# A change to a kernel

A Trainium2 kernel in raw Bass. Each change is traced through the code before it is run; then its result is given, and at the end why.

## The inputs

From the reference program:

~~~python
kernel_name = 'mk_prb_d1_jaxref_r8_eb7d6d'
~~~

The reference program's inputs, by name, type and shape:

~~~text
L0_attn_x: float32 [4, 1024, 128]
L0_attn_norm_g: float32 [128]
L0_attn_norm_b: float32 [128]
L0_attn_qw: float32 [128, 128]
L0_attn_kw: float32 [128, 128]
L0_attn_vw: float32 [128, 128]
L0_attn_ow: float32 [128, 128]
L0_attn_ob: float32 [128]
L0_attn_ffn_norm_g: float32 [128]
L0_attn_ffn_norm_b: float32 [128]
L0_attn_w1: float32 [256, 128]
L0_attn_b1: float32 [256]
L0_attn_w2: float32 [128, 256]
L0_attn_b2: float32 [128]
L0_ffn_wqkv: float32 [2, 128, 1536]
L0_ffn_q_scale: float32 [2, 64]
L0_ffn_k_scale: float32 [2, 64]
L0_ffn_wo: float32 [2, 512, 128]
L0_ffn_ln_g: float32 [2, 128]
L0_ffn_ln_b: float32 [2, 128]
L0_ffn_w1: float32 [2, 128, 682]
L0_ffn_b1: float32 [2, 682]
L0_ffn_w2: float32 [2, 341, 128]
L0_ffn_b2: float32 [2, 128]
~~~

## The kernel

This version passes the check below. Parts that the changes do not touch are left out, as marked.

~~~python
from contextlib import ExitStack
import concourse.bass as bass
import numpy as np
from concourse import mybir
F32 = mybir.dt.float32
BF16 = mybir.dt.bfloat16
ALU = mybir.AluOpType
ACT = mybir.ActivationFunctionType
AX = mybir.AxisListType
P = 128
NB = 4
T = 1024
NT = T // P
D = 128
RH, RD = 16, 8
BL = 32
NBL = P // BL
NG = 4
DEPTH = 2
H, DH = 8, 64
INNER = H * DH
WIN = 64
HID = int(D * 4 * 2 / 3)
CHUNKS = [(0, 128), (128, 128), (256, HID - 256)]
NC = len(CHUNKS)
EPS = 1e-5
MASKED = -1e30
C_ID, C_GRP, C_GQ, C_GK, C_BD, C_VM, C_CAUSAL = 0, 128, 256, 384, 512, 640, 768
C_HM = C_CAUSAL + BL
C_GM, C_SD = C_HM + NG, C_HM + 2 * NG
C_END = C_SD + 1
# ... lines 32 to 62 left out
    before = (i[:WIN, None] <= i[None, :WIN])
# ... lines 64 to 71 left out
def need(eng, sem, value):
    if isinstance(value, int) and value <= 0:
        return
    eng.wait_ge(sem, value)
def program(nc, a, out):
    with ExitStack() as ctx:
        def sb(name, shape, dt=F32):
            return ctx.enter_context(nc.sbuf_tensor(name, shape, dt))
        def sem(name):
            return ctx.enter_context(nc.semaphore(name))
# ... lines 82 to 106 left out
        COLS = {"ng": 0, "nb": 1, "ob": 2, "fg": 3, "fb": 4, "b1a": 5, "b2a": 7,
                "lg": 8, "lb": 10, "b2": 12}
        def c(name, k=0):
            return col[:, COLS[name] + k:COLS[name] + k + 1]
        aT = sb("aT", [P, 8, P])
        x = sb("x", [P, NB, NT, D])
        x1T = x[:, :, :, :].rearrange("p b t d -> p b (t d)")
        xnT = sb("xnT", [P, NB, 1 + T])
        x2T = sb("x2T", [P, NB, 1 + T])
        bst = sb("bst", [P, NB, 6])
        mv = sb("mv", [P, NT, NB, 2])
# ... lines 118 to 126 left out
        gsh = [sb(f"gsh{k}", [P, NB]) for k in range(2)]
        hT = sb("hT", [P, NB, P])
        sq = sb("sq", [P, 2 * INNER])
        ss = sb("ss", [P, 2, 2 * H])
# ... lines 131 to 144 left out
        oT = sb("oT", [P, 4, P])
        xr = sb("xr", [P, NB, 1 + P])
        lmv = sb("lmv", [P, NB, 2])
        lbst = sb("lbst", [P, NB, 6])
        lvar = sb("lvar", [P, NB])
        lrs = sb("lrs", [P, NB])
        hn = sb("hn", [P, NB, D])
        hs = hn
        hnT = sb("hnT", [P, NB * P])
        gg = sb("gg", [P, 2, NB * P])
# ... lines 155 to 169 left out
        before = m1[:, 1, :].rearrange("p (u c n) -> p u c n", u=2, c=NBL)
        ayT = m2[:, 1, 0:NB * P]
        afh = xa4[:, :, :, :, :].rearrange("p s c g n -> p s (c g n)")
        att = state
        fin = aqk[:, :, :, :].rearrange("p u g n -> p (u g) n")
        xs = sb("xs", [P, NB, D])
        osb = aqkT[:, :, :, :].rearrange("p u g n -> p (u g) n")
        pQK = ctx.enter_context(nc.psum_tensor("pQK", [P, 1024], F32))
        pV = ctx.enter_context(nc.psum_tensor("pV", [P, 512], F32))
        pT = ctx.enter_context(nc.psum_tensor("pT", [P, 1024], F32))
        pS = ctx.enter_context(nc.psum_tensor("pS", [P, 1024], F32))
        pM = ctx.enter_context(nc.psum_tensor("pM", [P, 512], F32))
        x_ld = [sem(f"x_ld{b}") for b in range(NB)]
        cst_ld, tab_ld, aw_ld, w_ld, gain_ld, col_ld = (
            sem(n) for n in ("cst_ld", "tab_ld", "aw_ld", "w_ld", "gain_ld", "col_ld"))
        memset_done, mask_done = sem("memset_done"), sem("mask_done")
        xst_done, agg_done, st_done, var_done, rstd_done, xn_done, xnt_mm, xnt_ev, cs_done = (
            sem(n) for n in ("xst_done", "agg_done", "st_done", "var_done", "rstd_done", "xn_done", "xnt_mm", "xnt_ev", "cs_done"))
        awt_mm, awt_ev, be_mm, be_done, w1g_done, rope_done = (
            sem(n) for n in ("awt_mm", "awt_ev", "be_mm", "be_done", "w1g_done", "rope_done"))
        gn = [{n: sem(f"gn{k}_{n}") for n in ("agg", "dve", "mm", "var", "rs", "done")} for k in range(2)]
        LS = {n: sem(n) for n in (
            "carried", "v_kept", "h_low", "h_high", "qk_mm", "v_mm", "sq_done", "ss_done", "mul_done", "max_ss", "rn_done", "add_done",
            "qkn_done", "t_mm", "t_ev", "v_ev", "s_mm", "mx_done", "sub_done", "exp_done",
            "pt_mm", "pt_ev", "o_mm", "rec_done", "o_done", "ot_mm", "ot_ev", "wo_mm", "xr_carried", "xr_done", "hs",
            "ln_mm", "ln_bst", "ln_st", "ln_eps", "ln_rs", "hn_done", "hnt_mm", "hnt_ev", "ag_mm", "gelu_done",
            "hf_done", "w2_mm", "x2_done")}
        A = {n: sem(f"a_{n}") for n in (
            "xa", "xa4", "qkv_mm", "sqq", "v", "floor", "rs", "qk", "t_mm", "t_ev", "vx_mm", "vx", "kx", "qx", "st_mm", "sm",
            "kv_mm", "kvm", "before", "y_mm", "yt", "state", "ow_mm", "x1", "cs")}
        G = {n: sem(f"g_{n}") for n in ("xa", "w1_mm", "silu", "w2_mm", "att", "fin", "fin_mm", "xs", "osb", "out")}
        x_steps = a["L0_attn_x"].rearrange("b (t p) d -> t p b d", p=P)
        out_steps = out.rearrange("b (t p) d -> t p b d", p=P)
        block = ctx.enter_context(nc.Block())
        def need_apart(eng, sem, value):
            if isinstance(value, int):
                return need(eng, sem, value)
            register = eng.to_reg(value)
            eng.wait_ge(cst_ld, 32)
            eng.wait_ge(sem, register)
        def step_count(step):
            return NT * step[0] + step[1]
        def count(step, b):
            return NB * step_count(step) + b
        def is_first(step):
            return isinstance(step[1], int) and step[1] == 0
        def is_start(step):
            return step[0] == 0 and is_first(step)
        def at(new, old, k):
            step = new if k >= 0 else old
            return (step, k % NB, count(step, k % NB)) if step else None
        def run_bodies(eng, body, between):
            body((0, 0), None, None)
            body((0, 1), (0, 0), None)
            with eng.Fori(2, NT) as t:
                body((0, t), (0, t - 1), (0, t - 2))
            body((1, 0), (0, NT - 1), (0, NT - 2))
            between()
            body((1, 1), (1, 0), (0, NT - 1))
            with eng.Fori(2, NT) as t:
                body((1, t), (1, t - 1), (1, t - 2))
            body(None, (1, NT - 1), (1, NT - 2))
            body(None, None, (1, NT - 1))
        @block.sync
        def _(sp):
            for b in range(NB):
                sp.dma_start(x[:, b, :, :], a["L0_attn_x"][b].rearrange("(t p) d -> p t d", p=P)).then_inc(x_ld[b], 16)
            sp.dma_start(tab[:, :, :, :], a["k_tab"]).then_inc(tab_ld, 16)
            for l in range(DEPTH):
                sp.dma_start(wqkv[:, l, :], a["L0_ffn_wqkv"][l]).then_inc(w_ld, 16)
                sp.dma_start(wo[:, l, :, :], a["L0_ffn_wo"][l].rearrange("(c p) d -> p c d", p=P)).then_inc(w_ld, 16)
                sp.dma_start(w1[:, l, :], a["L0_ffn_w1"][l]).then_inc(w_ld, 16)
                sp.dma_start(w2[:, l, 0:2, :], a["L0_ffn_w2"][l, 0:2 * P, :].rearrange("(c p) d -> p c d", p=P)).then_inc(w_ld, 16)
                sp.dma_start(w2[0:CHUNKS[2][1], l, 2, :], a["L0_ffn_w2"][l, 2 * P:HID, :]).then_inc(w_ld, 16)
            sp.dma_start(xs[:, :, :], x_steps[0]).then_inc(G["xs"], 16)
            sp.wait_ge(G["osb"], 1)
            sp.dma_start(out_steps[0], osb[:, :, :]).then_inc(G["out"], 16)
            with sp.Fori(1, NT) as t:
                sp.wait_ge(G["out"], 16 * t)
                sp.dma_start(xs[:, :, :], x_steps[t]).then_inc(G["xs"], 16)
                sp.wait_ge(G["osb"], t + 1)
                sp.dma_start(out_steps[t], osb[:, :, :]).then_inc(G["out"], 16)
            sp.wait_ge(G["out"], 16 * NT)
        def pool_slot(eng, new, old, k):
            S = LS
            if new:
                l, t = new
                n = count(new, k)
                src = xnT if l == 0 else x2T
                if k == 0:
                    if l == 1:
                        need_apart(eng, S["x2_done"], t + 1)
                    pool_shift(eng, new, src, 0)
                if k < NB - 1:
                    pool_shift(eng, new, src, k + 1)
                need_apart(eng, S["ss_done"], n + 1)
                eng.tensor_scalar(rn[:, k % 2, :], ss[:, k % 2, :], 1e-24, None, ALU.max).then_inc(S["max_ss"], 1)
                eng.wait_ge(S["max_ss"], n + 1)
                eng.tensor_tensor(rn[:, k % 2, :], rn[:, k % 2, :], half_neg[:, 0:2 * H], ALU.pow).then_inc(S["rn_done"], 1)
            if k == NB - 1 and new and new[0] == 0:
                pool_retention_norm(eng, new[1], 0)
            if old and k == NB - 1:
                ct = step_count(old)
                need_apart(eng, S["ln_st"], NB * ct + NB)
                eng.tensor_scalar(lvar[:, :], lmv[:, :, 1], EPS, None, ALU.add).then_inc(S["ln_eps"], 1)
                eng.wait_ge(S["ln_eps"], ct + 1)
                eng.tensor_tensor(lrs[:, :], lvar[:, :], half_neg[:, 0:NB], ALU.pow).then_inc(S["ln_rs"], 1)
            if new:
                eng.wait_ge(S["mul_done"], 2 * n + 2)
                eng.tensor_tensor(m1[:, k % 2, :], m1[:, k % 2, :], m2[:, k % 2, :], ALU.add).then_inc(S["add_done"], 1)
                eng.wait_ge(S["add_done"], n + 1)
                eng.wait_ge(S["rn_done"], n + 1)
                need(eng, S["t_mm"], n - 1)
                eng.tensor_tensor(qkn[:, k % 2, :].rearrange("p (h d) -> p h d", d=DH),
                                  m1[:, k % 2, :].rearrange("p (h d) -> p h d", d=DH),
                                  rn[:, k % 2, :].unsqueeze(2).broadcast_to([P, 2 * H, DH]),
                                  ALU.mult).then_inc(S["qkn_done"], 1)
            if old and k == 0 and not is_start(old):
                need_apart(eng, S["hs"], 2 * step_count(old))
                if is_first(old):
                    eng.memset(xr[:, :, 0:1], 0.0).then_inc(S["xr_carried"], 1)
                else:
                    eng.tensor_copy(xr[:, :, 0:1], xr[:, :, P:P + 1]).then_inc(S["xr_carried"], 1)
        def pool_shift(eng, step, src, b):
            need_apart(eng, LS["qk_mm"], count(step, b) - 3)
            eng.tensor_copy(hT[0:64, b, :], src[0:64, b, bass.ds(step[1] * P + 1, P)]).then_inc(LS["h_low"], 1)
        def pool_retention_norm(eng, t, b):
            n = 4 * t + b
            need_apart(eng, A["sqq"], 2 * n + 2)
            eng.tensor_scalar(ars[:, b % 2, :], ass[:, b % 2, :], 1e-24, None, ALU.max).then_inc(A["floor"], 1)
            eng.wait_ge(A["floor"], n + 1)
            eng.tensor_tensor(ars[:, b % 2, :], ars[:, b % 2, :], half_neg[:, 0:2], ALU.pow).then_inc(A["rs"], 1)
        def pool_retention(eng, t):
            for b in range(NB):
                pool_mask_qk(eng, t, b)
                if b < NB - 1:
                    pool_retention_norm(eng, t, b + 1)
        def pool_mask_qk(eng, t, b):
            n = 4 * t + b
            shape = [P, NBL, NG, BL]
            eng.wait_ge(A["t_ev"], n + 1)
            need(eng, A["st_mm"], n - 1)
            eng.tensor_tensor(kx[:, b % 2, :, :, :],
                              aqkT[:, b % 2, 1, :].rearrange("p (c n) -> p c n", c=NBL).unsqueeze(2).broadcast_to(shape),
                              place_mask.unsqueeze(1).unsqueeze(3).broadcast_to(shape), ALU.mult).then_inc(A["kx"], 1)
            need(eng, A["y_mm"], n - 1)
            eng.tensor_tensor(qx[:, b % 2, :, :, :],
                              aqkT[:, b % 2, 0, :].rearrange("p (c n) -> p c n", c=NBL).unsqueeze(2).broadcast_to(shape),
                              group_mask.unsqueeze(1).unsqueeze(3).broadcast_to(shape), ALU.mult).then_inc(A["qx"], 1)
        def pool_group_norm(eng, k):
            g = gn[k]
            eng.wait_ge(g["var"], 1)
            eng.tensor_tensor(grs[:, :], gtmp[:, 0, :], half_neg[:, 0:NB], ALU.pow).then_inc(g["rs"], 1)
        @block.gpsimd
        def _(eng):
            eng.memset(half_neg[:, :], -0.5).then_inc(memset_done, 1)
            eng.memset(state[:, :, :], 0.0).then_inc(memset_done, 1)
            eng.memset(xnT[:, :, 0:1], 0.0).then_inc(memset_done, 1)
            eng.memset(x2T[:, :, 0:1], 0.0).then_inc(memset_done, 1)
            for b in range(NB):
                eng.memset(kT[b][:, :, P:P + WIN], 0.0).then_inc(memset_done, 1)
                eng.memset(vmix[b][:, :, 0:DH], 0.0).then_inc(memset_done, 1)
                eng.memset(vown[b][:, :, DH:DH + 1], 1.0).then_inc(memset_done, 1)
                eng.memset(vmix[b][:, :, DH:DH + 1], 1.0).then_inc(memset_done, 1)
            eng.memset(xr[:, :, 0:1], 0.0).then_inc(memset_done, 1)
            eng.wait_ge(memset_done, 5 + 4 * NB)
            eng.wait_ge(st_done, NT)
# ... lines 337 to 340 left out
            eng.wait_ge(tab_ld, 16)
            eng.wait_ge(gain_ld, 16 * 4)
            for l in range(DEPTH):
                for g in range(2):
                    eng.tensor_tensor(rope[l][:, :, g, :], tab[:, :, g, :],
                                      gain[:, l, g, :].unsqueeze(1).broadcast_to([P, NT, DH]),
                                      ALU.mult).then_inc(rope_done, 1)
                    for s in range(2):
                        eng.tensor_tensor(rope[l][:, :, 2 + g, 32 * s:32 * s + 32], tab[:, :, 2 + g, 32 * s:32 * s + 32],
                                          gain[:, l, g, 32 - 32 * s:64 - 32 * s].unsqueeze(1).broadcast_to([P, NT, 32]),
                                          ALU.mult).then_inc(rope_done, 1)
            pool_group_norm(eng, 0)
            def body(new, old, ff):
                for k in range(NB):
                    pool_slot(eng, new, old, k)
                if new and new[0] == 0:
                    pool_retention(eng, new[1])
            run_bodies(eng, body, lambda: pool_group_norm(eng, 1))
        def act_shift(eng, step, b):
            src = xnT if step[0] == 0 else x2T
            need(eng, LS["qk_mm"], count(step, b) - 3)
            eng.activation(hT[64:P, b, :], src[64:P, b, bass.ds(step[1] * P, P)], ACT.Copy).then_inc(LS["h_high"], 1)
        def act_slot(eng, new, old, ff, k):
            S = LS
            if new:
                n = count(new, k)
                if k == 0:
                    if new[0] == 1:
                        eng.wait_ge(S["x2_done"], new[1] + 1)
                    act_shift(eng, new, 0)
                if k < NB - 1:
                    act_shift(eng, new, k + 1)
                if not is_start(new):
                    need(eng, S["o_mm"], n - 3)
                    eng.activation(vmix[k][64:P, :, 0:DH], vown[k][64:P, :, 0:DH], ACT.Copy).then_inc(S["v_kept"], 1)
                    eng.activation(kT[k][:, :, P:P + WIN], kT[k][:, :, WIN:P], ACT.Copy).then_inc(S["carried"], 1)
            turned = at(new, old, k - 2)
            if turned:
                step, b, m = turned
                eng.wait_ge(S["t_mm"], m + 1)
                eng.activation(qT[:, :, :], pT[:, 0:512].rearrange("p (c n) -> p c n", c=4), ACT.Copy).then_inc(S["t_ev"], 1)
                if not is_start(step):
                    eng.wait_ge(S["carried"], m - 3)
                eng.activation(kT[b][:, :, 0:P], pT[:, 512:1024].rearrange("p (c n) -> p c n", c=4), ACT.Copy).then_inc(S["t_ev"], 1)
            if new:
                eng.wait_ge(S["v_mm"], n + 1)
                if not is_start(new):
                    eng.wait_ge(S["v_kept"], n - 3)
                values = pV[:, :].rearrange("p (h d) -> p h d", h=H)
                eng.activation(vown[k][:, :, 0:DH], values, ACT.Copy).then_inc(S["v_ev"], 1)
                eng.activation(vmix[k][0:64, :, 0:DH], values[0:64], ACT.Copy).then_inc(S["v_ev"], 1)
            if k > 0:
                act_output(eng, old, k)
            if ff and ff[0] == 1 and k == 1:
                act_block_ffn(eng, ff[1])
            if ff and k == 0:
                eng.wait_ge(S["hnt_mm"], step_count(ff) + 1)
                eng.activation(hnT[:, :], pM[:, :], ACT.Copy).then_inc(S["hnt_ev"], 1)
            weighted = at(new, old, k - 3)
            if weighted:
                eng.wait_ge(S["pt_mm"], weighted[2] + 1)
                eng.activation(prT[:, :, :], pT[:, :].rearrange("p (h n) -> p h n", h=H), ACT.Copy).then_inc(S["pt_ev"], 1)
            if k == 0:
                if turned:
                    act_exp(eng, b, m)
                if ff:
                    act_gelu(eng, ff)
            if new:
                eng.wait_ge(S["qk_mm"], n + 1)
                need(eng, S["ss_done"], n)
                eng.activation(sq[:, :], pQK[:, :], ACT.Square).then_inc(S["sq_done"], 1)
            if k == 0:
                act_output(eng, old, 0)
            elif turned:
                act_exp(eng, b, m)
            if k == NB - 1 and new and new[0] == 0:
                act_retention_project(eng, new[1], 0)
            if old and k == NB - 1:
                eng.wait_ge(S["xr_done"], count(old, NB - 1) + 1)
                need(eng, S["hnt_mm"], step_count(old))
                eng.activation(hs[0:64, :, :], xr[0:64, :, 1:1 + P], ACT.Copy).then_inc(S["hs"], 1)
                eng.activation(hs[64:P, :, :], xr[64:P, :, 0:P], ACT.Copy).then_inc(S["hs"], 1)
        def act_exp(eng, b, n):
            eng.wait_ge(LS["sub_done"], n + 1)
            eng.activation(pr[:, b % 2, :, :], pr[:, b % 2, :, :], ACT.Exp).then_inc(LS["exp_done"], 1)
        def act_output(eng, step, b):
            if step:
                eng.wait_ge(LS["ot_mm"], count(step, b) + 1)
                eng.activation(oT[:, :, :], pM[:, :].rearrange("p (c n) -> p c n", c=4), ACT.Copy).then_inc(LS["ot_ev"], 1)
        def act_gelu(eng, step):
            S, l, ct = LS, step[0], step_count(step)
            for k, (lo, m) in enumerate(CHUNKS):
                eng.wait_ge(S["ag_mm"], NC * ct + k + 1)
                if k >= 2:
                    eng.wait_ge(S["hf_done"], NC * ct + k - 1)
                pag = pQK if k % 2 == 0 else pT
                eng.activation(gg[0:m, k % 2, :], pag[0:m, 512:1024], ACT.Gelu,
                               bias=b1e[0:m, l, 1, k:k + 1]).then_inc(S["gelu_done"], 1)
        def act_retention_project(eng, t, b):
# ... lines 440 to 443 left out
            eng.activation(xa4[:, b % 2, :, :, :],
                           xa[:, b, :].rearrange("p (c n) -> p c n", c=NBL).unsqueeze(2).broadcast_to(
                               [P, NBL, NG, BL]), ACT.Copy).then_inc(A["xa4"], 1)
            eng.wait_ge(A["qkv_mm"], n + 1)
            need(eng, A["rs"], n - 1)
# ... lines 449 to 452 left out
            need(eng, A["kv_mm"], n - 1)
            eng.activation(av[:, b % 2, :], pV[:, 2 * P:3 * P], ACT.Copy).then_inc(A["v"], 1)
        def act_retention(eng, t):
            for k in range(NB + 1):
                if k < NB:
# ... lines 458 to 460 left out
                    eng.activation(aqkT[:, k % 2, :, :], pS[:, 0:256].rearrange("p (g n) -> p g n", g=2),
                                   ACT.Copy).then_inc(A["t_ev"], 1)
                if k + 1 < NB:
                    act_retention_project(eng, t, k + 1)
                if k > 0:
                    b = k - 1
                    eng.wait_ge(A["y_mm"], 4 * t + b + 1)
                    for g in range(NG):
                        r = slice(BL * g, BL * g + BL)
                        eng.activation(ayT[r, b * P:(b + 1) * P].rearrange("p (c n) -> p c n", c=NBL),
                                       pT[r, 512:1024].rearrange("p (c g n) -> p c g n", c=NBL, g=NG)[:, :, g, :],
                                       ACT.Copy).then_inc(A["yt"], 1)
        def act_block_ffn(eng, t):
            for j in range(2):
                eng.wait_ge(G["w1_mm"], 2 * t + j + 1)
                eng.activation(afh[:, j, :], pQK[:, j * 512:(j + 1) * 512], ACT.Silu, bias=c("b1a", j)).then_inc(G["silu"], 1)
        @block.scalar
        def _(eng):
# ... lines 479 to 484 left out
            def column(name, ap, k=1):
                with nc.allow_non_contiguous_dma(reason="one value per partition"):
                    eng.dma_start(col[:, COLS[name]:COLS[name] + k], ap).then_inc(col_ld, 16)
# ... lines 488 to 502 left out
            for g in range(2):
                eng.wait_ge(awt_mm, g + 1)
                eng.activation(aT[:, 4 * g:4 * g + 4, :], pT[:, 512 * g:512 * g + 512].rearrange("p (k n) -> p k n", k=4),
                               ACT.Copy).then_inc(awt_ev, 1)
            eng.wait_ge(memset_done, 3)
            with eng.Fori(0, NT) as t:
                eng.wait_ge(xnt_mm, t + 1)
                eng.activation(xnT[:, :, bass.ds(t * P + 1, P)], pM[:, :].rearrange("p (b n) -> p b n", b=NB),
                               ACT.Copy).then_inc(xnt_ev, 1)
            eng.wait_ge(memset_done, 5 + 4 * NB)
            eng.wait_ge(be_done, 2)
            eng.wait_ge(col_ld, 16 * 18)
            def body(new, old, ff):
                for k in range(NB):
                    act_slot(eng, new, old, ff, k)
                if new and new[0] == 0:
                    act_retention(eng, new[1])
            run_bodies(eng, body, lambda: None)
        def dve_rotate(eng, step, k, weighted):
            S, (l, t), n = LS, step, count(step, k)
            qk = pQK[:, :].rearrange("p (g h d) -> p g h d", g=2, h=H)
            rot = pQK[:, :].rearrange("p (g h s d) -> p g h s d", g=2, h=H, s=2)[:, :, :, ::-1, :]
            cos = rope[l][:, t, 0:2, :].unsqueeze(2).broadcast_to([P, 2, H, DH])
            sin = rope[l][:, t, 2:4, :].rearrange("p g (s d) -> p g s d", s=2).unsqueeze(2).broadcast_to([P, 2, H, 2, 32])
            eng.wait_ge(S["sq_done"], n + 1)
            need(eng, S["max_ss"], n - 1)
            eng.tensor_reduce(ss[:, k % 2, :], sq[:, :].rearrange("p (h d) -> p h d", d=DH), AX.X,
                              ALU.add).then_inc(S["ss_done"], 1)
            need(eng, S["add_done"], n - 1)
            need(eng, S["qkn_done"], n - 1)
            eng.tensor_tensor(m1[:, k % 2, :].rearrange("p (g h d) -> p g h d", g=2, h=H), qk, cos,
                              ALU.mult).then_inc(S["mul_done"], 1)
            if weighted:
                dve_output(eng, weighted[2])
            eng.tensor_tensor(m2[:, k % 2, :].rearrange("p (g h s d) -> p g h s d", g=2, h=H, s=2), rot, sin,
                              ALU.mult).then_inc(S["mul_done"], 1)
        def dve_scores(eng, b, n):
            S = LS
            eng.wait_ge(S["s_mm"], n + 1)
            sc = pS[:, :].rearrange("p (h n) -> p h n", h=H)
            eng.tensor_reduce(mx[:, :], sc, AX.X, ALU.max).then_inc(S["mx_done"], 1)
            eng.wait_ge(S["mx_done"], n + 1)
            eng.tensor_tensor(pr[:, b % 2, :, :], sc, mx[:, :].unsqueeze(2).broadcast_to([P, H, P]),
                              ALU.subtract).then_inc(S["sub_done"], 1)
        def dve_output(eng, n):
            S = LS
            po = pS[:, :].rearrange("p (g z) -> p g z", g=2)[:, :, 0:4 * (DH + 1)].rearrange("p g (h d) -> p g h d", h=4)
            eng.wait_ge(S["o_mm"], n + 1)
            eng.reciprocal(rec[:, :, :], po[:, :, :, DH]).then_inc(S["rec_done"], 1)
            eng.wait_ge(S["rec_done"], n + 1)
            eng.tensor_tensor(o[:, :].rearrange("p (c g d) -> p g c d", g=2, d=DH), po[:, :, :, 0:DH],
                              rec[:, :, :].unsqueeze(3).broadcast_to([P, 2, 4, DH]), ALU.mult).then_inc(S["o_done"], 1)
        def dve_residual(eng, step, b):
            S, (l, t), n = LS, step, count(step, b)
            src = xnT if l == 0 else x2T
            eng.wait_ge(S["wo_mm"], n + 1)
            if not is_start(step):
                eng.wait_ge(S["xr_carried"], step_count(step))
            eng.tensor_tensor(xr[:, b, 1:1 + P], pM[:, 0:P], src[:, b, bass.ds(t * P + 1, P)],
                              ALU.add).then_inc(S["xr_done"], 1)
        def dve_slot(eng, new, old, ff, k):
            retain = k == NB - 1 and new and new[0] == 0
            if retain:
                dve_retention_in(eng, new[1])
            turned = at(new, old, k - 2)
            if turned:
                dve_scores(eng, turned[1], turned[2])
            if ff and k == 0:
                dve_ln_apply(eng, ff)
                dve_ffn(eng, ff)
            weighted = at(new, old, k - 3)
            if new:
                dve_rotate(eng, new, k, weighted)
            elif weighted:
                dve_output(eng, weighted[2])
            if old:
                dve_residual(eng, old, k)
            if ff and ff[0] == 1:
                (dve_block_in, dve_block_out, dve_final, lambda *_: None)[k](eng, ff[1])
            if retain:
                dve_retention_qk(eng, new[1], 0)
            if old and k == NB - 1:
                dve_ln(eng, old)
        def dve_ln(eng, step):
            S, ct = LS, step_count(step)
            eng.wait_ge(S["ln_mm"], ct + 1)
            for b in range(NB):
                eng.bn_stats(lbst[:, b, :], pM[:, b * D:(b + 1) * D]).then_inc(S["ln_bst"], 1)
            need_apart(eng, S["ln_bst"], NB * ct + NB)
            for b in range(NB):
                eng.bn_aggr(lmv[:, b, :], lbst[:, b, :]).then_inc(S["ln_st"], 1)
        def dve_ln_apply(eng, step):
            S, ct = LS, step_count(step)
            eng.wait_ge(S["ln_rs"], ct + 1)
            for b in range(NB):
                eng.tensor_scalar(hn[:, b, :], pM[:, b * D:(b + 1) * D], lmv[:, b, 0:1], lrs[:, b:b + 1],
                                  ALU.subtract, ALU.mult).then_inc(S["hn_done"], 1)
        def dve_ffn(eng, step):
            S, (l, t), ct = LS, step, step_count(step)
            for k, (lo, m) in enumerate(CHUNKS):
                pag = pQK if k % 2 == 0 else pT
                eng.wait_ge(S["gelu_done"], NC * ct + k + 1)
                eng.scalar_tensor_tensor(out=hf[0:m, k, :], in0=pag[0:m, 0:512], scalar=b1e[0:m, l, 0, k:k + 1],
                                         in1=gg[0:m, k % 2, :], op0=ALU.add, op1=ALU.mult).then_inc(S["hf_done"], 1)
            eng.wait_ge(S["w2_mm"], ct + 1)
            dst = x2T[:, :, bass.ds(t * P + 1, P)] if l == 0 else fin[:, :, :]
            eng.scalar_tensor_tensor(out=dst, in0=pM[:, :].rearrange("p (b n) -> p b n", b=NB), scalar=c("b2", l),
                                     in1=xr[:, :, 1:1 + P], op0=ALU.add, op1=ALU.add).then_inc(S["x2_done"], 1)
        def dve_retention_in(eng, t):
            need(eng, A["qkv_mm"], 4 * t)
            for b in range(NB):
                eng.tensor_scalar(xa[:, b, :], xnT[:, b, bass.ds(t * P + 1, P)], gsc[0][:, b:b + 1], gsh[0][:, b:b + 1],
                                  ALU.mult, ALU.add).then_inc(A["xa"], 1)
        def dve_retention_qk(eng, t, b):
            n = 4 * t + b
            eng.wait_ge(A["rs"], n + 1)
            eng.wait_ge(A["v"], n + 1)
            need(eng, A["kv_mm"], n - 1)
            for g, dec in enumerate((decay_q, decay_k)):
                eng.scalar_tensor_tensor(out=aqk[:, b % 2, g, :], in0=pV[:, g * P:(g + 1) * P],
                                         scalar=ars[:, b % 2, g:g + 1], in1=dec, op0=ALU.mult,
                                         op1=ALU.mult).then_inc(A["qk"], 1)
        def dve_retention(eng, t):
# ... lines 626 to 655 left out
            eng.wait_ge(A["ow_mm"], t + 1)
            eng.scalar_tensor_tensor(out=x1T[:, :, bass.ds(t * P, P)], in0=pS[:, 512:1024].rearrange("p (b n) -> p b n", b=NB),
                                     scalar=c("ob"), in1=xnT[:, :, bass.ds(t * P + 1, P)], op0=ALU.add,
                                     op1=ALU.add).then_inc(A["x1"], 1)
            eng.wait_ge(A["x1"], t + 1)
            for b in range(NB):
                eng.bn_stats(cbst[1][:, b, t, :], x1T[:, b, bass.ds(t * P, P)]).then_inc(A["cs"], 1)
        def dve_block_in(eng, t):
            for b in range(NB):
                eng.tensor_scalar(xa[:, b, :], x1T[:, b, bass.ds(t * P, P)], gsc[1][:, b:b + 1], gsh[1][:, b:b + 1],
                                  ALU.mult, ALU.add).then_inc(G["xa"], 1)
        def dve_block_out(eng, t):
            eng.wait_ge(G["w2_mm"], t + 1)
            eng.scalar_tensor_tensor(out=att[:, :, :], in0=pM[:, :].rearrange("p (b n) -> p b n", b=NB), scalar=c("b2a"),
                                     in1=x1T[:, :, bass.ds(t * P, P)], op0=ALU.add, op1=ALU.add).then_inc(G["att"], 1)
            eng.wait_ge(LS["x2_done"], NT + t + 1)
            eng.wait_ge(G["att"], t + 1)
            eng.tensor_tensor(fin[:, :, :], fin[:, :, :], att[:, :, :], ALU.add).then_inc(G["fin"], 1)
        def dve_final(eng, t):
            eng.wait_ge(G["fin_mm"], t + 1)
            eng.wait_ge(G["xs"], 16 * t + 16)
            eng.tensor_tensor(osb[:, :, :], pM[:, :].rearrange("p (b d) -> p b d", b=NB), xs[:, :, :],
                              ALU.add).then_inc(G["osb"], 1)
        def dve_group_norm(eng, k, gain_col, bias_col):
# ... lines 680 to 684 left out
            def then(ins):
                steps[0] += 1
                ins.then_inc(g["dve"], 1)
                eng.wait_ge(g["dve"], steps[0])
            then(eng.tensor_copy(cst2[:, 0, :], cmv[:, :, 0]))
            then(eng.tensor_tensor(cst2[:, 1, :], cmv[:, :, 0], cmv[:, :, 0], ALU.mult))
# ... lines 691 to 702 left out
        def _(eng):
# ... lines 704 to 716 left out
            def normalize(half):
                for u in range(2):
                    t = 2 * half + u
                    need(eng, xnt_mm, 2 * half)
                    for b in range(NB):
                        eng.tensor_scalar(xn[:, u, b, :], x[:, b, t, :], mv[:, t, b, 0:1], rstd[:, t, b:b + 1],
                                          ALU.subtract, ALU.mult).then_inc(xn_done, 1)
# ... lines 724 to 726 left out
            with eng.Fori(0, NT) as t:
                eng.wait_ge(xnt_ev, t + 1)
                for b in range(NB):
                    eng.bn_stats(cbst[0][:, b, t, :], xnT[:, b, bass.ds(t * P + 1, P)]).then_inc(cs_done, 1)
            eng.wait_ge(cs_done, NB * NT)
            eng.wait_ge(w_ld, 16 * 5 * DEPTH)
# ... lines 733 to 742 left out
            def body(new, old, ff):
                for k in range(NB):
                    dve_slot(eng, new, old, ff, k)
                if new and new[0] == 0:
                    dve_retention(eng, new[1])
            def between():
                eng.wait_ge(A["cs"], NB * NT)
                dve_group_norm(eng, 1, c("fg"), c("fb"))
            run_bodies(eng, body, between)
        def pe_turn(eng, b, n):
            S = LS
            eng.wait_ge(S["qkn_done"], n + 1)
            need(eng, S["t_ev"], 2 * n)
            need(eng, S["pt_ev"], n - 1)
            for j in range(8):
                mm = eng.transpose(pT[:, j * P:(j + 1) * P], qkn[:, b % 2, j * P:(j + 1) * P], ident)
            mm.then_inc(S["t_mm"], 1)
        def pe_scores(eng, step, b, n):
            S = LS
# ... lines 762 to 764 left out
            if b == 2:
                eng.wait_ge(A["x1"], step[1] + 1 if step[0] == 0 else NT)
            mask = mask16[:, 0 if is_first(step) else 1, :].unsqueeze(1).broadcast_to([P, 4, P])
            for g in range(2):
                eng.matmul(pS[:, g * 512:(g + 1) * 512], mask16[:, 2, :], mask, start=True, stop=False,
                           skip_group_check=True)
            kk = kT[b]
            for j in range(4):
                for g in range(2):
                    r = slice(64 * g, 64 * g + 64)
                    col0 = g * 512 + j * P
                    for w in range(2):
                        if w == 0:
                            for s, lo in enumerate((0, P)):
                                mm = eng.matmul(pS[0:64, col0 + 64 * s:col0 + 64 * s + 64], qT[r, j, 0:64],
                                                kk[r, j, lo:lo + 64], start=False, stop=True, skip_group_check=True)
                        else:
                            mm = eng.matmul(pS[64:P, col0:col0 + P], qT[r, j, 64:P], kk[r, j, 0:P],
                                            start=False, stop=True, skip_group_check=True)
            mm.then_inc(S["s_mm"], 1)
        def pe_turn_weights(eng, b, n, turned):
            S = LS
            eng.wait_ge(S["exp_done"], n + 1)
            need(eng, S["pt_ev"], n)
            if turned:
                eng.wait_ge(S["t_ev"], 2 * (n + 2))
            for j in range(8):
                mm = eng.transpose(pT[:, j * P:(j + 1) * P], pr[:, b % 2, j, :], ident)
            mm.then_inc(S["pt_mm"], 1)
        def pe_values(eng, b, n, turned):
            S = LS
# ... lines 796 to 800 left out
            for i in range(H):
                g, j = i // 4, i % 4
                for w in range(2):
                    col0 = g * 512 + j * (DH + 1)
                    mm = eng.matmul(pS[64 * w:64 * w + 64, col0:col0 + DH + 1], prT[:, i, 64 * w:64 * w + 64],
                                    (vown if w else vmix)[b][:, 2 * j + g, :], start=(j == 0), stop=True,
                                    skip_group_check=True)
            mm.then_inc(S["o_mm"], 1)
        def pe_turn_output(eng, n):
            S = LS
            eng.wait_ge(S["o_done"], n + 1)
            need(eng, S["xr_done"], n)
            for j in range(4):
                mm = eng.transpose(pM[:, j * P:(j + 1) * P], o[:, j * P:(j + 1) * P], ident)
            mm.then_inc(S["ot_mm"], 1)
        def pe_wo(eng, l, n):
            eng.wait_ge(LS["ot_ev"], n + 1)
            for j in range(4):
                mm = eng.matmul(pM[:, 0:P], wo[:, l, j, :], oT[:, j, :], start=(j == 0), stop=(j == 3))
            mm.then_inc(LS["wo_mm"], 1)
        def pe_slot(eng, new, old, ff, k):
            S = LS
            block_ffn = ff and ff[0] == 1
            turned = at(new, old, k - 2)
            weighted = at(new, old, k - 3)
            if turned:
                pe_turn(eng, turned[1], turned[2])
            if new:
                l, n = new[0], count(new, k)
                eng.wait_ge(S["h_low"], n + 1)
                eng.wait_ge(S["h_high"], n + 1)
                need(eng, S["v_ev"], 2 * n)
                eng.matmul(pV[:, :], hT[:, k, :], wqkv[:, l, 1024:1536], start=True, stop=True).then_inc(S["v_mm"], 1)
            if k > 0 and old:
                if k == 2 and block_ffn:
                    eng.wait_ge(G["att"], ff[1] + 1)
                if k == 3 and block_ffn:
                    eng.wait_ge(G["osb"], ff[1] + 1)
                pe_turn_output(eng, count(old, k))
            if k == 1 and block_ffn:
                need(eng, S["mul_done"], 2 * n if new else 0)
                eng.wait_ge(G["xa"], 4 * ff[1] + 4)
                for j in range(2):
                    eng.matmul(pQK[:, j * 512:(j + 1) * 512], aT[:, 4 + j, :], xa[:, :, :], start=True,
                               stop=True).then_inc(G["w1_mm"], 1)
            if turned:
                pe_scores(eng, *turned)
            if k == 0 and ff:
                ct = step_count(ff)
                eng.wait_ge(S["hn_done"], NB * ct + NB)
                for b in range(NB):
                    mm = eng.transpose(pM[:, b * P:(b + 1) * P], hn[:, b, :], ident)
# ... lines 853 to 857 left out
            if new:
                need(eng, S["mul_done"], 2 * n)
                if k == 1 and block_ffn:
                    eng.wait_ge(G["silu"], 2 * ff[1] + 2)
                for g in range(2):
                    mm = eng.matmul(pQK[:, g * 512:(g + 1) * 512], hT[:, k, :], wqkv[:, l, g * 512:(g + 1) * 512],
                                    start=True, stop=True)
                mm.then_inc(S["qk_mm"], 1)
            if k == 0 and old:
                if ff:
                    eng.wait_ge(S["x2_done"], step_count(ff) + 1)
                pe_turn_output(eng, count(old, 0))
            if k > 0 and old:
                pe_wo(eng, old[0], count(old, k))
            if k == NB - 1 and new and new[0] == 0:
                pe_retention_project(eng, new[1], 0)
            if weighted:
                pe_values(eng, weighted[1], weighted[2], turned)
            if k == 0 and old:
                pe_wo(eng, old[0], count(old, 0))
            if k == 1 and block_ffn:
                eng.wait_ge(G["silu"], 2 * ff[1] + 2)
                if old:
                    eng.wait_ge(S["xr_done"], count(old, 1) + 1)
                for j in range(2):
                    mm = eng.matmul(pM[:, :], aT[:, 6 + j, :], afh[:, j, :], start=(j == 0), stop=(j == 1))
                mm.then_inc(G["w2_mm"], 1)
            if k == 2 and block_ffn:
                eng.wait_ge(G["fin"], ff[1] + 1)
                if old:
                    eng.wait_ge(S["xr_done"], count(old, 2) + 1)
                for b in range(NB):
                    mm = eng.transpose(pM[:, b * P:(b + 1) * P], fin[:, b, :], ident)
                mm.then_inc(G["fin_mm"], 1)
            if k == NB - 1 and old:
                eng.wait_ge(S["hs"], 2 * step_count(old) + 2)
                for b in range(NB):
                    mm = eng.transpose(pM[:, b * P:(b + 1) * P], hs[:, b, :], ident)
                mm.then_inc(S["ln_mm"], 1)
        def pe_ffn(eng, step, weighted):
            S, l, ct = LS, step[0], step_count(step)
            eng.wait_ge(S["hnt_ev"], ct + 1)
            last = isinstance(step[1], int) and ct == DEPTH * NT - 1
            eng.wait_ge(S["mul_done"], 2 * NB * (ct + (1 if last else 2)))
            if weighted:
                eng.wait_ge(S["pt_ev"], weighted[2] + 1)
            for k, (lo, m) in enumerate(CHUNKS):
                pag = pQK if k % 2 == 0 else pT
                if k == 2:
                    eng.wait_ge(S["hf_done"], NC * ct + 1)
# ... lines 908 to 915 left out
        def pe_retention_project(eng, t, b):
            n = 4 * t + b
            if b == 0:
                eng.wait_ge(A["xa"], 4 * t + 4)
                eng.wait_ge(LS["v_ev"], 2 * (4 * t + 4))
            need(eng, A["qk"], 2 * n)
            eng.matmul(pV[:, 0:3 * P], xa[:, b, :], aT[:, 0:3, :], start=True, stop=True).then_inc(A["qkv_mm"], 1)
        def pe_retention(eng, t):
            eng.wait_ge(LS["pt_ev"], 4 * t + 1)
            eng.wait_ge(LS["o_done"], 4 * t + 1)
            for k in range(NB + 1):
# ... lines 927 to 935 left out
                if k < NB:
# ... lines 937 to 942 left out
                    if k == 0:
                        eng.wait_ge(LS["mul_done"], 8 * t + 8)
                    need(eng, A["kvm"], n)
                    for c_ in range(NBL):
                        rows = slice(0, (c_ + 1) * BL)
                        mm = eng.matmul(pQK[:, 512 + c_ * P:512 + (c_ + 1) * P], aqk[rows, k % 2, 1, :], av[rows, k % 2, :],
                                        start=True, stop=True)
                    mm.then_inc(A["kv_mm"], 1)
                if k > 0:
# ... lines 952 to 956 left out
                    for c_ in range(NBL):
                        cols = slice(512 + c_ * P, 512 + (c_ + 1) * P)
                        eng.matmul(pT[:, cols], vx[:, b % 2, c_, :], sm[:, b % 2, c_, :, :], start=True, stop=False)
                        mm = eng.matmul(pT[:, cols], before[:, b % 2, c_ - 1, :] if c_ else state[:, b, :],
                                        qx[:, b % 2, c_, :, :], start=False, stop=True)
                    mm.then_inc(A["y_mm"], 1)
# ... lines 963 to 973 left out
        def pe_group_norm(eng, k):
            eng.wait_ge(gn[k]["dve"], 3)
            eng.matmul(pV[:, 0:2 * NB], group_avg, cst2[:, :, :], start=True, stop=True).then_inc(gn[k]["mm"], 1)
        @block.tensor
        def _(eng):
# ... lines 979 to 984 left out
            def transpose_normalized(half):
                for u in range(2):
                    t = 2 * half + u
                    eng.wait_ge(xn_done, 4 * t + 4)
                    need(eng, xnt_ev, t)
                    for b in range(NB):
                        mm = eng.transpose(pM[:, b * P:(b + 1) * P], xn[:, u, b, :], ident)
                    mm.then_inc(xnt_mm, 1)
# ... lines 993 to 999 left out
                    for k, (lo, m) in enumerate(CHUNKS):
                        at = 64 + (l * 2 + s) * NC + k
                        mm = eng.matmul(pV[0:m, at:at + 1], w1[:, l, s * HID + lo:s * HID + lo + m], c("lb", l),
                                        start=True, stop=True)
            mm.then_inc(be_mm, 1)
            eng.wait_ge(be_done, 2)
            pe_group_norm(eng, 0)
            eng.wait_ge(gn[0]["done"], 1)
            eng.wait_ge(w1g_done, DEPTH)
            eng.wait_ge(awt_ev, 2)
            eng.wait_ge(xnt_ev, NT)
            eng.wait_ge(mask_done, 1)
            eng.wait_ge(memset_done, 5 + 4 * NB)
            def body(new, old, ff):
                for k in range(NB):
                    pe_slot(eng, new, old, ff, k)
                if new and new[0] == 0:
                    pe_retention(eng, new[1])
            def between():
                eng.wait_ge(LS["v_ev"], 2 * (4 * NT + 4))
                pe_group_norm(eng, 1)
            run_bodies(eng, body, between)
_INS = ["L0_attn_x", "L0_attn_norm_g", "L0_attn_norm_b", "L0_attn_qw", "L0_attn_kw", "L0_attn_vw", "L0_attn_ow",
        "L0_attn_ob", "L0_attn_ffn_norm_g", "L0_attn_ffn_norm_b", "L0_attn_w1", "L0_attn_b1", "L0_attn_w2",
        "L0_attn_b2", "L0_ffn_wqkv", "L0_ffn_q_scale", "L0_ffn_k_scale", "L0_ffn_wo", "L0_ffn_ln_g", "L0_ffn_ln_b",
        "L0_ffn_w1", "L0_ffn_b1", "L0_ffn_w2", "L0_ffn_b2"]
def kernel(**inputs):
    import concourse.bacc as _bacc
    from concourse.bass_utils import run_bass_kernel_spmd as _run
    nc = _bacc.Bacc("TRN2", target_bir_lowering=False, num_devices=1)
    cst, tab, mask = constants()
    arrays = {"k_cst": cst, "k_tab": tab, "k_mask": mask}
    arrays.update({n: np.ascontiguousarray(inputs[n]) for n in _INS})
    aps = {n: nc.dram_tensor("in_" + n, v.shape, mybir.dt.from_np(v.dtype), kind="ExternalInput").ap()
           for n, v in arrays.items()}
    out = nc.dram_tensor("out_0", (NB, T, D), F32, kind="ExternalOutput").ap()
    program(nc, aps, out)
    r = _run(nc, [{"in_" + n: v for n, v in arrays.items()}], core_ids=[0])
    return r.results[0]["out_0"]
~~~

## The check

Each version is built for the chip and then run in the instruction-level simulator with its race detector on. The run must end, and the outputs must be finite and agree with the reference within bounds. A version can fail by a data race, a semaphore race, a deadlock, NaN or inf, wrong values, a read of memory that it has not written, or a refusal by the build. The simulator fills memory that was never written with NaN and refuses most reads of bytes that still belong to an earlier tile.

## Change 1, to the kernel above

~~~diff
--- before.py
+++ after.py
@@ -189,7 +189,7 @@
             sem(n) for n in ("awt_mm", "awt_ev", "be_mm", "be_done", "w1g_done", "rope_done"))
         gn = [{n: sem(f"gn{k}_{n}") for n in ("agg", "dve", "mm", "var", "rs", "done")} for k in range(2)]
         LS = {n: sem(n) for n in (
-            "carried", "v_kept", "h_low", "h_high", "qk_mm", "v_mm", "sq_done", "ss_done", "mul_done", "max_ss", "rn_done", "add_done",
+            "carried", "v_kept", "h_ready", "qk_mm", "v_mm", "sq_done", "ss_done", "mul_done", "max_ss", "rn_done", "add_done",
             "qkn_done", "t_mm", "t_ev", "v_ev", "s_mm", "mx_done", "sub_done", "exp_done",
             "pt_mm", "pt_ev", "o_mm", "rec_done", "o_done", "ot_mm", "ot_ev", "wo_mm", "xr_carried", "xr_done", "hs",
             "ln_mm", "ln_bst", "ln_st", "ln_eps", "ln_rs", "hn_done", "hnt_mm", "hnt_ev", "ag_mm", "gelu_done",
@@ -252,16 +252,14 @@
             sp.wait_ge(G["out"], 16 * NT)
         def pool_slot(eng, new, old, k):
             S = LS
+            if old and k == 0 and not is_start(old):
+                need_apart(eng, S["hs"], 2 * step_count(old))
+                if is_first(old):
+                    eng.memset(xr[:, :, 0:1], 0.0).then_inc(S["xr_carried"], 1)
+                else:
+                    eng.tensor_copy(xr[:, :, 0:1], xr[:, :, P:P + 1]).then_inc(S["xr_carried"], 1)
             if new:
-                l, t = new
                 n = count(new, k)
-                src = xnT if l == 0 else x2T
-                if k == 0:
-                    if l == 1:
-                        need_apart(eng, S["x2_done"], t + 1)
-                    pool_shift(eng, new, src, 0)
-                if k < NB - 1:
-                    pool_shift(eng, new, src, k + 1)
                 need_apart(eng, S["ss_done"], n + 1)
                 eng.tensor_scalar(rn[:, k % 2, :], ss[:, k % 2, :], 1e-24, None, ALU.max).then_inc(S["max_ss"], 1)
                 eng.wait_ge(S["max_ss"], n + 1)
@@ -284,15 +282,6 @@
                                   m1[:, k % 2, :].rearrange("p (h d) -> p h d", d=DH),
                                   rn[:, k % 2, :].unsqueeze(2).broadcast_to([P, 2 * H, DH]),
                                   ALU.mult).then_inc(S["qkn_done"], 1)
-            if old and k == 0 and not is_start(old):
-                need_apart(eng, S["hs"], 2 * step_count(old))
-                if is_first(old):
-                    eng.memset(xr[:, :, 0:1], 0.0).then_inc(S["xr_carried"], 1)
-                else:
-                    eng.tensor_copy(xr[:, :, 0:1], xr[:, :, P:P + 1]).then_inc(S["xr_carried"], 1)
-        def pool_shift(eng, step, src, b):
-            need_apart(eng, LS["qk_mm"], count(step, b) - 3)
-            eng.tensor_copy(hT[0:64, b, :], src[0:64, b, bass.ds(step[1] * P + 1, P)]).then_inc(LS["h_low"], 1)
         def pool_retention_norm(eng, t, b):
             n = 4 * t + b
             need_apart(eng, A["sqq"], 2 * n + 2)
@@ -359,7 +348,9 @@
         def act_shift(eng, step, b):
             src = xnT if step[0] == 0 else x2T
             need(eng, LS["qk_mm"], count(step, b) - 3)
-            eng.activation(hT[64:P, b, :], src[64:P, b, bass.ds(step[1] * P, P)], ACT.Copy).then_inc(LS["h_high"], 1)
+            for rows, back in ((slice(0, 64), 0), (slice(64, P), 1)):
+                eng.activation(hT[rows, b, :], src[rows, b, bass.ds(step[1] * P + 1 - back, P)],
+                               ACT.Copy).then_inc(LS["h_ready"], 1)
         def act_slot(eng, new, old, ff, k):
             S = LS
             if new:
@@ -565,18 +556,21 @@
             if retain:
                 dve_retention_in(eng, new[1])
             turned = at(new, old, k - 2)
+            if ff and k == 0:
+                dve_ln_apply(eng, ff)
             if turned:
                 dve_scores(eng, turned[1], turned[2])
             if ff and k == 0:
-                dve_ln_apply(eng, ff)
                 dve_ffn(eng, ff)
+            if k > 0 and old:
+                dve_residual(eng, old, k)
             weighted = at(new, old, k - 3)
             if new:
                 dve_rotate(eng, new, k, weighted)
             elif weighted:
                 dve_output(eng, weighted[2])
-            if old:
-                dve_residual(eng, old, k)
+            if k == 0 and old:
+                dve_residual(eng, old, 0)
             if ff and ff[0] == 1:
                 (dve_block_in, dve_block_out, dve_final, lambda *_: None)[k](eng, ff[1])
             if retain:
@@ -827,8 +821,7 @@
                 pe_turn(eng, turned[1], turned[2])
             if new:
                 l, n = new[0], count(new, k)
-                eng.wait_ge(S["h_low"], n + 1)
-                eng.wait_ge(S["h_high"], n + 1)
+                eng.wait_ge(S["h_ready"], 2 * n + 2)
                 need(eng, S["v_ev"], 2 * n)
                 eng.matmul(pV[:, :], hT[:, k, :], wqkv[:, l, 1024:1536], start=True, stop=True).then_inc(S["v_mm"], 1)
             if k > 0 and old:
~~~

### Trace

1. The diff, in order.
 - Semaphores: `h_low` and `h_high` become one, `h_ready`.
 - `pool_slot`: the `xr` carry moves from the end of slot 0 to its front. The shift calls and their `x2_done` wait go, and so does `pool_shift` with its `qk_mm` wait.
 - `act_shift`: writes both halves of `hT[:, b, :]`, with two increments of `h_ready`.
 - `dve_slot`: `dve_ln_apply` (pM, lmv, lrs, hn) moves ahead of `dve_scores` (pS, pr). For k > 0 `dve_residual` (pM, xr) moves ahead of `dve_rotate` (pQK, m1, m2, o).
 - `pe_slot`: two waits become `S["h_ready"], 2 * n + 2`.

2. Does the count of `h_ready` name the right tiles? ACT issues shift 0 and shift 1 in slot 0, shift 2 in slot 1, shift 3 in slot 2, and none in slot 3. The order is therefore the item order n = 0, 1, 2, ... across bodies, two increments each. For n = 0 PE waits for 2; for n = 5 (step (0,1), k = 1) for 12; for the last, n = 63, for 128. One engine makes all the increments, and the Trainium skill's PSUM page calls the ScalarE queue strict FIFO, with engine-attached increments firing on completion. At value 2n+2 both halves of item n are written. No `h_low` or `h_high` is left in the printed users.

3. Are the new rows read from the right columns? With `back` 0, rows 0 to 63 read from `step[1] * P + 1`, as `pool_shift` did. With `back` 1, rows 64 to 127 read from `step[1] * P`, as before. The largest start is 7·128+1 = 897, which ends at 1025, exactly the width `1 + T`. Both row ranges start at 0 or 64 in input and output, and the operands are fp32 in SBUF, legal for a ScalarE copy.

4. Who writes what the low half reads? In layer 0 it is `xnT`, which ACT evacuates in its own loop. ACT later waits `be_done` 2, and DVE had waited `xnt_ev` up to NT before its `cs_done` work. Part of that DVE chain is left out. The high half reads outputs of the same evacuating instructions, which cover all 128 partitions, so the new half depends on the same producer and wait. In layer 1 it is `x2T`, and ACT does `eng.wait_ge(S["x2_done"], new[1] + 1)` in slot 0 before its first shift. For (1,0) that is 1 and for (1,7) it is 8, and x2 of (0,7) comes from `ff` in body (1,1). The wait can be met well before body (1,7).

5. May `hT` be overwritten that early? Item n reuses the buffer of item n-4. `need(eng, LS["qk_mm"], count(step, b) - 3)` proves that qk matmuls 0 to n-4 completed, and the V matmul of the same item precedes its qk matmul on PE, where matmuls complete in order. The wait precedes both copies. The WAR closes for the low rows too.

6. What did Pool lose with `x2_done` and `qk_mm`? Its remaining accesses are rn, m1, m2, qkn, xr and the retention tiles. The `rn` maximum of item n overwrites what the qkn product of item n-2 read. Pool waits `ss_done` n+1, which follows `sq_done`, which follows qk matmul n. PE issued that matmul after `pe_turn` of item n-2, whose wait is `qkn_done` n-1, so the product is done. `qkn` itself keeps `t_mm` n-1 and the m1 add keeps `mul_done`. Nothing left rested on the removed waits.

7. Can the carry at the front of Pool's slot 0 block the loop? For old = (0,1) it waits `hs` 2, made by ACT in slot 3 of the previous body. That `hs` needs `xr_done` of that body's residual 3 and, from the next step on, an earlier `hnt_mm`, none of which needs Pool's next body. For (1,0) it waits 16 and does the memset. Pool gets past it.

8. Is the carried data right? The copy reads `xr` column 128 after both `hs` copies, which followed the residuals, and writes column 0 after ACT read it. Residual 0 still does `eng.wait_ge(S["xr_carried"], step_count(step))` before overwriting column 128: 1 for (0,1), 8 for (1,0), 15 for (1,7), one carry per step after the start. `dve_ffn` reads only columns 1 to 128, so it does not meet the write of column 0; the carry merely shares a read of column 128 with it.

9. Can `dve_ln_apply` before `dve_scores` deadlock? It waits `ln_rs` ct+1. Pool produces that in slot 3 of the body where this step was `old`, after DVE's `dve_ln`. Pool's preceding retention norm there needs `sqq` from ACT's projection, which belongs to the same earlier body. No scores of the new body are needed. In the other direction ACT's slot 0 waits `hnt_mm` before `act_exp`; PE reaches those transposes after `pe_scores`, and they need `hn_done`, now earlier. In body(None, None, (1,7)) there are no scores, and only the `ln_rs` wait matters. No cycle.

10. Is the pM read of `dve_ln_apply` safe in its new place? PE last wrote pM for `ln_mm`, and in slot 0 its next printed pM write follows `eng.wait_ge(S["hn_done"], NB * ct + NB)`. `hn` aliases `hs`, whose readers are the `ln_mm` transposes, completed before `ln_st` and hence `ln_rs`. Both hazards are held by waits.

11. The sharper question: does residual k, now before rotate k, wait on something that rotate k makes? It needs `wo_mm` of (old,k). On PE in slot k = 1: pe_turn, V matmul, `pe_turn_output` (old,1) needing `o_done`, which comes from `dve_output` inside rotate 0, since `at(new, old, 0 - 3)` is (old,1). Likewise slot 1 gives old 2 and slot 2 gives old 3. Then `pe_scores`, answered by `dve_scores`, which still precedes the residual. Then qk matmul k needs `mul_done` 2n, that is rotates up to n-1 only. `pe_wo` needs `ot_ev`, which ACT makes after `v_ev` and before it waits for `sq`. Rotate k is nowhere in that chain.

12. With block work in slot 1, qk also waits `silu`. ACT's `act_block_ffn` follows `act_output` and needs `w1_mm`, which needs `G["xa"]` from DVE slot 0 and `mul_done` 2n. Slot 2 needs `att` from slot 1, and slot 3 needs `osb` from slot 2. All lie before the residual of that slot. Some waits in pe_scores, pe_values and pe_slot are left out; this rests on the printed ones.

13. Does an earlier `xr_done` release a pM write too soon? It is attached to the residual that reads pM[:, 0:P], so `pe_turn_output`, `w2_mm` and `fin_mm` still follow that read. `o` is rewritten by `dve_output` inside rotate k only after `sq_done`, hence after qk k and the `pe_turn_output` before it. In the body without `new`, `o_mm` gives the same order. Residual 0 stays after `dve_ffn`, so the `xr` that x2 reads is still the old step.

14. Forecast: no fault met. The riskiest new access is ACT's write of `hT[0:64, b, :]`, closed by the `qk_mm` wait in `act_shift` on one side and `h_ready` 2n+2 on the other. The riskiest reordering is the early residual, closed by `o_done` coming a slot before. The left-out lines leave a small doubt. The version should pass.

Verdict before the run: it passes the check (chance of passing: 90 in 100).

### Result

The version failed with a data race.

~~~text
PsumBankConflict: PSUM bank conflict (core 0): DVE READ(pV) and the earlier PE WRITE(pV) both use PSUM bank 2, partitions 0-31, and nothing orders them: the earlier instruction is PE instruction #3242 and engine DVE is only synchronized with PE instructions through #3233.
Prior Instruction I-5064 :  PE Matmult wait:S[v_ev]>=72 out=[dt.float32@pV_set:[[512, 128], [1, 512]]] in=[dt.float32@wqkv_set+2560:[[3072, 128], [1, 512]], dt.float32@hT_set:[[512, 128], [1, 128]]] start_tensor_calc=True stop_tensor_calc=True tile_size=(128, 128) tile_position=(0, 0)  update:S[v_mm]++1
Current Instruction I-2773 : DVE TensorCopy wait:S[gn1_mm]>=1 out=[dt.float32@gst_set:[[8, 128], [1, 8]]] in=[dt.float32@pV_set:[[512, 128], [1, 8]]]  update:S[gn1_dve]++1
~~~

## Trying a fix

The message pairs PE's V matmul, waiting `v_ev` 72, with DVE's copy into `gst`, which waits `gn1_mm` 1. Since 72 = 2·36, the matmul is item 36, step (1,1), k = 0. PE's `between` writes `pV[:, 0:2 * NB]` and then enters that body, where `v_ev` covers only ACT's reads. Before the change, `h_low` 37 came from Pool after `pool_group_norm(eng, 1)`, whose `g["var"]` wait follows DVE's copy. Change 1 moved that shift to ACT, whose `between` is empty, so `h_ready` 74 carries no such order. PE must wait until DVE has read pV. `var` is the old edge, printed for both norms; the line making it is left out, likely after the copy. The first norm already has PE's `done` wait.

~~~diff
--- before.py
+++ after.py
@@ -1012,4 +1012,5 @@
                 eng.wait_ge(LS["v_ev"], 2 * (4 * NT + 4))
                 pe_group_norm(eng, 1)
+                eng.wait_ge(gn[1]["var"], 1)
             run_bodies(eng, body, between)
 _INS = ["L0_attn_x", "L0_attn_norm_g", "L0_attn_norm_b", "L0_attn_qw", "L0_attn_kw", "L0_attn_vw", "L0_attn_ow",
~~~

PE's next pV write now follows DVE's read through `var`, the edge that Pool used to pass on. DVE needs only PE's body (1,0) and `gn1_mm` to reach it, both issued before the new wait, so no cycle appears. Pool waits for the same value 1, so the count fits. The remaining risk is another ordering that Pool's shifts supplied and that left-out lines hide; the printed buffers show none, so a pass is likely. Chance of passing: 88 in 100.

The patched version passed the check.

The pass confirms that PE needed an order after DVE's read of pV; it was not run on a chip. That `var` follows the copy was a guess at left-out lines, and the pass bears it out. The patch cures the fault and keeps the shift on ACT. It also holds back `pe_turn` of body (1,1), though that writes pT. The wait could instead stand before that body's first V matmul.

## Why change 1 failed

A TensorE write to a PSUM bank needs an order after another engine's earlier read of the same bank and quadrant. Here Pool's wait in its own `between` lent PE that order, and a wait on ACT's reads cannot replace it. A chip could be harmed: the Trainium skill's PSUM page says a TensorE write beside a VectorE read of one bank and quadrant raises `PSUM_COLLISION`, and mostly returns wrong data. V values could also replace the averages (not run).

The trace in hindsight. Steps 2, 5 and 6 followed `hT`, the semaphore counts and Pool's remaining tiles. None asked what else PE's old `h_low` wait ordered. Step 6 closed with "Nothing left rested on the removed waits", having looked only at Pool's accesses, while the lost edge ran from Pool to PE. Its list of those accesses was also incomplete: it leaves out `ss`, `lmv`, `lvar`, `lrs` and the `gtmp` and `grs` of `pool_group_norm`.

No step visited the `between` functions. The printed lines `run_bodies(eng, body, lambda: pool_group_norm(eng, 1))` on Pool and `run_bodies(eng, body, lambda: None)` on ACT show the gap. PE's wait for `gn[0]["done"]` after the first norm, with no such wait after the second, was a further sign; the patched version puts a wait there.

Step 13 also gives a reason that fails for k = 0: there `pe_turn_output(eng, count(old, 0))` follows the qk matmul, so `sq_done` does not cover it. The conclusion stands, because `pe_values` comes later on PE and `dve_output` waits for `o_mm`.

To carry over. When a producer moves from one engine to another, list what the old engine had waited for before its increment, between loops included, and check that each consumer of that semaphore still gets those of the orders that its own later accesses need, for buffers other than the one produced as well.
